# Transformer layer with two attentions and a routed top-two expert feed-forward

A Trainium2 kernel in raw Bass, and a series of changes to it. Each change is traced through the code, then its result is given.

Python code builds one instruction list per engine: `run` adds one to the engine's semaphore and returns a token, and `wait` queues a wait for a token returned earlier. In the cross-attention part each group of four heads takes 32 steps `(h, mt)`: TensorE writes scores into banks 0 to 2, ScalarE writes their exponentials into one of four `probs` buffers, and TensorE accumulates numerators in bank 6. GpSimd adds each odd step's buffer into the even one, and `denominators` accumulates those sums in bank 7 two steps later, driven by `pending` and `clock`. Meanwhile `maxima` issues pieces of `max_pass` for the next group, and `shift_pass` turns the result into extra rows of `q_stack`. `probs_free`, `bank_free` and `q_free` hold tokens that guard reuse.

## The inputs

The reference program's inputs, by name, type and shape:

~~~text
x: float32 [2, 1024, 512]
ctx_1024: float32 [2, 2048, 512]
L0_attn_Wq: float32 [512, 512]
L0_attn_bq: float32 [512]
L0_attn_Wk: float32 [512, 512]
L0_attn_bk: float32 [512]
L0_attn_Wv: float32 [512, 512]
L0_attn_bv: float32 [512]
L0_attn_Wo: float32 [512, 512]
L0_attn_bo: float32 [512]
L0_xattn_wq: float32 [512, 512]
L0_xattn_wk: float32 [512, 512]
L0_xattn_wv: float32 [512, 512]
L0_xattn_wo: float32 [512, 512]
L0_xattn_bo: float32 [512]
L0_ffn_router_w: float32 [512, 8]
L0_ffn_router_b: float32 [8]
L0_ffn_w1: float32 [8, 512, 1024]
L0_ffn_b1: float32 [8, 1024]
L0_ffn_w2: float32 [8, 1024, 512]
L0_ffn_b2: float32 [8, 512]
~~~

## The kernel

This version passes the check below. Parts that the changes do not touch are left out, as marked.

~~~python
import numpy as np
from contextlib import ExitStack
import concourse.bass as bass
from concourse import mybir
F32 = mybir.dt.float32
F32R = mybir.dt.float32r
I32 = mybir.dt.int32
U32 = mybir.dt.uint32
ALU = mybir.AluOpType
ACT = mybir.ActivationFunctionType
AX = mybir.AxisListType
P = 128
B, T, M, D = 2, 1024, 2048, 512
H, DH = 16, 32
HG = P // DH
NG = H // HG
NC = D // P
NT = T // P
NTOK = B * T
MT = M // P
HALF = 512
NH = T // HALF
E, F, TOPK = 8, 1024, 2
NF = F // P
CAP = -(-5 * NTOK * TOPK // (4 * E))
NS = CAP // P
SLOTS = E * CAP
SCALE = float(DH) ** -0.5
EPS = 1e-5
STK = 3 * DH
SHIFT = 2
RSQRT_MAGIC = 0x5F3759DF
class Engine:
    def __init__(self, handle, sem):
        self.handle, self.sem, self.count, self.queue, self.seen = handle, sem, 0, [], {}
    def wait(self, *tokens):
        for token in tokens:
            if token is None:
                continue
            sem, value = token
            if self.seen.get(id(sem), 0) < value:
                self.seen[id(sem)] = value
                self.queue.append((None, (sem, value), {}, None, 0))
    def quiet(self, fn, *args, **kw):
        self.queue.append((fn, args, kw, None, 0))
    def run(self, fn, *args, **kw):
        self.count += 1
        self.queue.append((fn, args, kw, self.sem, 1))
        return (self.sem, self.count)
    def then(self, fn, *args, **kw):
        if self.count:
            self.wait((self.sem, self.count))
        return self.run(fn, *args, **kw)
    def dma(self, stream, out, in_, **kw):
        stream.count += 16
        self.queue.append((self.handle.dma_start, (out, in_), kw, stream.sem, 16))
        return (stream.sem, stream.count)
    def indirect(self, stream, **kw):
        stream.count += 16
        self.queue.append((self.handle.indirect_dma_start, (), kw, stream.sem, 16))
        return (stream.sem, stream.count)
    def last(self):
        return (self.sem, self.count) if self.count else None
    def emit(self):
        for fn, args, kw, sem, by in self.queue:
            if fn is None:
                self.handle.wait_ge(*args)
            elif sem is None:
                fn(*args, **kw)
            else:
                fn(*args, **kw).then_inc(sem, by)
class Stream:
    def __init__(self, sem):
        self.sem, self.count = sem, 0
    def all(self):
        return (self.sem, self.count) if self.count else None
def program(nc, t):
    ctx = ExitStack()
    with ctx:
        def sem(name):
            return ctx.enter_context(nc.semaphore(name))
# ... lines 82 to 88 left out
        def stream(name):
            streams.append(Stream(sem(name)))
            return streams[-1]
        def streams_of(name, n):
            return [stream(f"{name}{i}") for i in range(n)]
        def sb(scope, name, shape, dt=F32):
            return scope.enter_context(nc.sbuf_tensor(name, shape, dt))
        V, S, G = nc.vector, nc.scalar, nc.gpsimd
        q_parts = nc.dram_tensor("q_parts", (B, H, 2, DH, T), F32).ap()
        k_parts = nc.dram_tensor("k_parts", (B, H, 2, DH, M), F32).ap()
        v_rows = nc.dram_tensor("v_rows", (B, NG, P, MT, P), F32).ap()
        x1_rows = nc.dram_tensor("x1_rows", (NTOK, D), F32).ap()
        x2_rows = nc.dram_tensor("x2_rows", (NTOK + P, D), F32).ap()
        y_rows = nc.dram_tensor("y_rows", (NTOK + P, D), F32).ap()
        slot_table = nc.dram_tensor("slot_table", (SLOTS + P, 2), I32).ap()
        pairs = [ctx.enter_context(nc.psum_tensor(f"banks{2 * i}", [P, 2, HALF], F32)) for i in range(4)]
        bank_free = [None] * 8
        def bank(i):
            return pairs[i // 2][:, i % 2, :]
        def accumulate(out, operands, start=True, stop=True):
            for n, (lhsT, rhs) in enumerate(operands):
                first, last = start and n == 0, stop and n == len(operands) - 1
                issue = pe.run if n == len(operands) - 1 else pe.quiet
                done = issue(nc.tensor.matmul, out, lhsT, rhs, start=first, stop=last)
            return done
        identity = sb(ctx, "identity", [P, P])
        same_head = sb(ctx, "same_head", [P, P])
# ... lines 116 to 139 left out
        def rsqrt_of_variances(n):
            var, a, b, y = mean_var[:, 0:n, 1], rs_a[:, 0:n], rs_b[:, 0:n], rs_y[:, 0:n]
            dve.then(V.tensor_scalar, a, var, EPS, None, ALU.add)
            dve.then(V.tensor_scalar, y.bitcast(I32), a.bitcast(I32), 1, None, ALU.logical_shift_right)
            dve.then(V.tensor_scalar, y.bitcast(I32), y.bitcast(I32), -1.0, float(RSQRT_MAGIC), ALU.mult, ALU.add)
            dve.then(V.tensor_scalar, a, a, -0.5, None, ALU.mult)
            for _ in range(4):
                dve.then(V.tensor_tensor, b, y, y, ALU.mult)
                dve.then(V.tensor_tensor, b, b, a, ALU.mult)
                done = dve.then(V.scalar_tensor_tensor, y, b, 1.5, y, ALU.add, ALU.mult)
            return done
        def tile_statistics(row, n):
            dve.then(V.bn_stats, stats[:, :], row)
            return dve.then(V.bn_aggr, mean_var[:, n, :], stats[:, :])
        def normalise(out, row, n):
            return dve.run(V.tensor_scalar, out, row, mean_var[:, n, 0:1], rs_y[:, n:n + 1],
                           ALU.subtract, ALU.mult)
        def join(*extra):
            ends = [x.last() for x in engines] + [s.all() for s in streams] + list(extra)
            for engine in engines:
                engine.wait(*ends)
# ... lines 161 to 163 left out
        with ExitStack() as scope:
# ... lines 165 to 187 left out
            def load_weight(name, src):
                return sp.dma(w_in[name], weights[name][:, :, :], t[src].rearrange("(c p) n -> p c n", p=P))
            ready = {}
            xt_ready = [None] * B
# ... lines 192 to 207 left out
            def next_bank():
                nonlocal turn
                i = turn % 8
                turn += 1
                pe.wait(bank_free[i])
                return i
            exp_free = [None, None]
            for b in range(B):
# ... lines 216 to 221 left out
                for n in range(NT):
# ... lines 223 to 229 left out
                    bank_free[i] = a
                    c_ = dve.then(V.tensor_scalar, low[s][:, :], pre[s][:, :], 0.0, None, ALU.min)
                    act.wait(c_, exp_free[s])
                    ex = act.run(S.activation, exped[s][:, :], low[s][:, :], ACT.Exp)
# ... lines 234 to 245 left out
                for g in range(NG):
# ... lines 247 to 252 left out
                    kv_ready = bank_free[i] = dve.run(V.tensor_scalar, kv[:, g, P:P + HG], head_of[:, :],
                                                      bank(i)[:, P:P + 1], None, ALU.mult)
                for h in range(NH):
                    for g in range(NG):
                        s = g % 2
# ... lines 258 to 262 left out
                        lo_ = dve.run(V.tensor_scalar, low[s][:, :], bank(i), bq_col[:, g:g + 1], 0.0,
                                      ALU.add, ALU.min)
                        act.wait(lo_, exp_free[s])
                        act.run(S.activation, exped[s][:, :], low[s][:, :], ACT.Exp)
# ... lines 267 to 347 left out
        with ExitStack() as scope:
# ... lines 349 to 361 left out
            def load_ctx(n):
                if n < len(chunks):
                    b, mc = chunks[n]
                    sp.wait(ctx_free[n % 2])
                    ctx_ready[n] = sp.dma(ctx_in[n % 2], ctx_t[n % 2][:, :, :],
                                          t["ctx_t"][b][:, mc * HALF:(mc + 1) * HALF]
                                          .rearrange("(c p) m -> p c m", p=P))
# ... lines 369 to 399 left out
        with ExitStack() as scope:
            k_stack = [sb(scope, f"k_stack{i}", [P, HG, M], F32R) for i in range(2)]
            q_stack = [sb(scope, f"q_stack{i}", [P, HG, T], F32R) for i in range(2)]
            v_grp = [sb(scope, f"v_grp{i}", [P, MT, P]) for i in range(2)]
            NP = 4
            probs = [sb(scope, f"probs{i}", [P, HG, HALF]) for i in range(NP)]
            heads_t = sb(scope, "heads_t", [P, NG, T])
            xwo = sb(scope, "xwo_t", [P, NC, D])
# ... lines 408 to 427 left out
            KCH = M // HALF
            k_in = [streams_of(f"k_in{i}_", KCH) for i in range(2)]
            q_in = [streams_of(f"q_in{i}_", NH) for i in range(2)]
            shift_in = streams_of("shift_in", 2)
            v_in = streams_of("v_in", 2)
# ... lines 433 to 436 left out
            pe.wait(*one_rows)
            def load_k(n, c, free=None):
                if n >= len(groups):
                    return
                b, g = groups[n]
                src = k_parts[b, g * HG:(g + 1) * HG, :, :, c * HALF:(c + 1) * HALF]
                dst = k_stack[n % 2][:, :, c * HALF:(c + 1) * HALF].bitcast(F32)
                sp.wait(free)
                sp.dma(k_in[n % 2][c], dst[0:2 * DH], src.rearrange("j l r m -> (l r) j m"))
                k_ready[n, c] = sp.dma(k_in[n % 2][c], dst[2 * DH:STK], src[:, 0].rearrange("j r m -> r j m"))
            def load_q(n, h, free=None):
                if n >= len(groups):
                    return
                b, g = groups[n]
                src = q_parts[b, g * HG:(g + 1) * HG, :, :, h * HALF:(h + 1) * HALF]
                dst = q_stack[n % 2][:, :, h * HALF:(h + 1) * HALF].bitcast(F32)
                sp.wait(free)
                sp.dma(q_in[n % 2][h], dst[0:DH], src[:, 0].rearrange("j r m -> r j m"))
                q_ready[n, h] = sp.dma(q_in[n % 2][h], dst[DH:STK], src.rearrange("j l r m -> (l r) j m"))
            def load_v(n, free=None):
                if n >= len(groups):
                    return
                b, g = groups[n]
                sp.wait(free)
                v_ready[n] = sp.dma(v_in[n % 2], v_grp[n % 2][:, :, :], v_rows[b, g])
            NUM, DEN = 6, 7
            class Ring:
                def __init__(self, *banks):
                    self.banks, self.turn = banks, 0
                def __call__(self):
                    i = self.banks[self.turn % len(self.banks)]
                    self.turn += 1
                    pe.wait(bank_free[i])
                    return i
            next_score_bank, next_s_bank = Ring(0, 1, 2), Ring(3, 4, 5)
            def max_pass(n):
# ... lines 473 to 484 left out
            shift_taken = [None]
            def shift_pass(n):
                dve.wait(shift_taken[0])
                dve.then(V.tensor_reduce, neg_max[:, :, :], max4[:, :, :, :], AX.X, ALU.max)
                dve.then(V.tensor_scalar, neg_max[:, :, :], neg_max[:, :, :], -1.0, None, ALU.mult)
                dve.then(V.tensor_copy, max_hi[:, :, :], neg_max[:, :, :])
                dve.then(V.tensor_copy, max_parts[:, :, 0, :], max_hi[:, :, :].bitcast(F32))
                parts_ready = dve.then(V.tensor_tensor, max_parts[:, :, 1, :], neg_max[:, :, :],
                                       max_hi[:, :, :].bitcast(F32), ALU.subtract)
                pe.wait(parts_ready)
                for h in range(NH):
                    i = next_s_bank()
                    for q in range(HALF // P):
                        nt = h * (HALF // P) + q
                        done = accumulate(bank(i)[0:SHIFT * HG, q * P:(q + 1) * P],
                                          [(max_parts[:, nt, :, :].rearrange("p l j -> p (l j)"), identity[:, :])])
                    act.wait(done, shift_in[(n - 1) % 2].all())
                    rows = bank_free[i] = act.run(S.activation, shift_rows[:, h * HALF:(h + 1) * HALF],
                                                  bank(i)[0:SHIFT * HG, :], ACT.Copy)
                shift_taken[0] = done
                sp.wait(rows, q_free[n % 2])
                for part in range(SHIFT):
                    shift_ready[n] = sp.dma(shift_in[n % 2], q_stack[n % 2][STK + part:STK + part + 1, :, :].bitcast(F32),
                                            shift_rows[part * HG:(part + 1) * HG, :].bitcast(F32))
            q_free = [None, None]
            probs_free = [None] * NP
            probs_turn = 0
            heads_free = None
            xwo_ready = sp.dma(xwo_in, xwo[:, :, :], t["xwo_t"].rearrange("(c p) n -> p c n", p=P))
            xwo_ready = sp.dma(xwo_in, xbo_row[:, :], t["L0_xattn_bo"].partition_broadcast(P))
            for n in range(2):
                for h in range(NH):
                    load_q(n, h)
                for c in range(KCH):
                    load_k(n, c)
                load_v(n)
            for _ in max_pass(0):
                pass
            shift_pass(0)
            def project_rows(b):
                sp.wait(x2_out.all(), dve.last())
# ... lines 526 to 539 left out
                dve.wait(rsqrt_of_variances(NT))
                logit_bank = DEN
                pe.wait(bank_free[DEN])
                x2t_free = [None, None]
                for n in range(NT):
                    x2_ready = normalise(y_nat[:, n, :], y_nat[:, n, :], n)
                    pe.wait(x2_ready)
                    i = next_s_bank()
                    for c in range(NC):
                        issue = pe.run if c == NC - 1 else pe.quiet
                        done = issue(nc.tensor.transpose, bank(i)[:, c * P:(c + 1) * P],
                                     y_nat[:, n, c * P:(c + 1) * P], identity[:, :])
                    act.wait(done, x2t_free[n % 2])
                    xt = bank_free[i] = act.run(S.activation, x2_t[n % 2][:, :, :].rearrange("p c n -> p (c n)"),
                                                bank(i), ACT.Copy)
                    pe.wait(xt)
                    x2t_free[n % 2] = logits_done = accumulate(
                        bank(logit_bank)[:, n * E:(n + 1) * E],
                        [(x2_t[n % 2][:, c, :], router_w[:, c, :]) for c in range(NC)])
                sp.wait(x2_ready)
                for rows in (x2_rows, y_rows):
                    sp.dma(x2_out, rows[b * T:(b + 1) * T, :].rearrange("(n p) d -> p n d", p=P), y_nat[:, :, :])
                def per_tile(x):
                    return x[:, :].unsqueeze(2).to_broadcast([P, NT, E])
                def per_expert(x):
                    return x[:, :].unsqueeze(1).to_broadcast([P, NT, E])
                def third(x, k):
                    return x[:, :, k:k + 1].to_broadcast([P, NT, E])
                dve.wait(logits_done)
                bank_free[DEN] = dve.then(V.tensor_tensor, lg[:, :, :],
                                          bank(DEN)[:, 0:NT * E].rearrange("p (n e) -> p n e", n=NT),
                                          per_expert(router_bias), ALU.add)
                dve.then(V.reduce_max, col["max"][:, :], lg[:, :, :], AX.X)
                lg_ready = dve.then(V.tensor_tensor, lg[:, :, :], lg[:, :, :], per_tile(col["max"]), ALU.subtract)
                act.wait(lg_ready)
                ex_ready = act.run(S.activation, ex8[:, :, :], lg[:, :, :], ACT.Exp)
                dve.wait(ex_ready)
                dve.then(V.reduce_sum, col["sum"][:, :], ex8[:, :, :], AX.X)
                dve.then(V.reciprocal, col["r"][:, :], col["sum"][:, :])
                pr_ready = dve.then(V.tensor_tensor, pr[:, :, :], ex8[:, :, :], per_tile(col["r"]), ALU.mult)
                dve.wait(pr_ready)
                for n in range(NT):
                    top_done = dve.run(V.max, top8[:, n, :], pr[:, n, :])
                dve.wait(top_done)
                for n in range(NT):
                    dve.run(V.max_index, idx8[:, n, :], top8[:, n, :], pr[:, n, :])
                dve.then(V.tensor_copy, idxf[:, :, :], idx8[:, :, :])
                dve.then(V.tensor_tensor, oh0[:, :, :], per_expert(expert_no), third(idxf, 0), ALU.is_equal)
                dve.then(V.tensor_tensor, oh1[:, :, :], per_expert(expert_no), third(idxf, 1), ALU.is_equal)
                ms_ready = dve.then(V.tensor_tensor, ms[:, :, :], oh0[:, :, :], oh1[:, :, :], ALU.add)
                pe.wait(ms_ready, bank_free[DEN])
                for n in range(NT):
                    k = (b * NT + n) % 2
                    pe.wait(dve.last())
                    ranks_done = accumulate(bank(DEN)[:, n * E:(n + 1) * E],
                                            [(earlier[:, :], ms[:, n, :]), (ones[:, :], before[k][:, :])])
                    dve.wait(ranks_done)
                    dve.then(V.tensor_tensor, before[1 - k][:, :], before[k][:, :], ms[:, n, :], ALU.add)
                rank = bank(DEN)[:, 0:NT * E].rearrange("p (n e) -> p n e", n=NT)
                dve.wait(ranks_done)
                dve.then(V.tensor_scalar, kp[:, :, :], rank, float(CAP), None, ALU.is_lt)
                bank_free[DEN] = dve.then(V.tensor_tensor, sv[:, :, :], rank, per_expert(expert_base), ALU.add)
                dve.then(V.tensor_tensor, col["s"][:, :], top8[:, :, 0], top8[:, :, 1], ALU.add)
                dve.then(V.tensor_scalar, col["s"][:, :], col["s"][:, :], 1e-9, None, ALU.max)
                dve.then(V.reciprocal, col["r"][:, :], col["s"][:, :])
                tiles = slice(b * NT, (b + 1) * NT)
                for k, oh in enumerate((oh0, oh1)):
                    dve.then(V.tensor_tensor, tmp[:, :, :], oh[:, :, :], sv[:, :, :], ALU.mult)
                    dve.then(V.reduce_sum, col["slot"][:, :], tmp[:, :, :], AX.X)
                    dve.then(V.tensor_tensor, tmp[:, :, :], oh[:, :, :], kp[:, :, :], ALU.mult)
                    dve.then(V.reduce_sum, col["k"][:, :], tmp[:, :, :], AX.X)
                    dve.then(V.tensor_scalar, col["slot"][:, :], col["slot"][:, :], dump_slot[:, :], None,
                             ALU.subtract)
                    dve.then(V.tensor_tensor, col["slot"][:, :], col["slot"][:, :], col["k"][:, :], ALU.mult)
                    dve.then(V.tensor_scalar, col["slot"][:, :], col["slot"][:, :], dump_slot[:, :], None, ALU.add)
                    dve.then(V.tensor_copy, slot_i[:, tiles, k], col["slot"][:, :])
                    dve.then(V.tensor_tensor, entry[:, tiles, k, 1].bitcast(F32), top8[:, :, k], col["r"][:, :],
                             ALU.mult)
                    entry_ready = dve.then(V.tensor_copy, entry[:, tiles, k, 0], token_id[:, tiles])
                pool.wait(entry_ready, scratch_init.all())
                for n in range(b * NT, (b + 1) * NT):
                    for k in range(TOPK):
                        pool.wait(table_out.all())
                        pool.indirect(table_out, out=slot_table,
                                      out_offset=bass.IndirectOffsetOnAxis(ap=slot_i[:, n, k:k + 1], axis=0),
                                      in_=entry[:, n, k, :], in_offset=None)
                return heads_done
            divisions = []
            PIECE = HALF // 8
            def divide(pieces):
                nonlocal heads_ready
                for _ in range(min(pieces, len(divisions))):
                    copied, g, h, q = divisions.pop(0)
                    dve.wait(copied, heads_free)
                    cols = slice(q * PIECE, (q + 1) * PIECE)
                    dve.run(V.reciprocal, den_c[:, cols], den_c[:, cols])
                    heads_ready = dve.then(V.tensor_tensor, heads_t[:, g, h * HALF + q * PIECE:h * HALF + (q + 1) * PIECE],
                                           num_c[:, cols], den_c[:, cols], ALU.mult)
            pending = []
            clock = 0
            def denominators(until):
                while pending and pending[0][0] <= until:
                    _, q, summed, mt, g, h = pending.pop(0)
                    pe.wait(summed)
                    if mt == 1:
                        pe.wait(bank_free[DEN])
                    for j in range(HG):
                        den_done = accumulate(bank(DEN)[j * DH:(j + 1) * DH, :],
                                              [(ones[:, 0:DH], probs[q][:, j, :])],
                                              start=mt == 1, stop=mt == MT - 1)
                    probs_free[q] = (den_done,)
                    if mt == MT - 1:
                        act.wait(den_done, heads_ready)
                        bank_free[DEN] = copied = act.run(S.activation, den_c[:, :], bank(DEN), ACT.Copy)
                        divisions.extend((copied, g, h, q) for q in range(HALF // PIECE))
            heads_ready = None
            for n, (b, g) in enumerate(groups):
                ks, qs, vs = k_stack[n % 2], q_stack[n % 2], v_grp[n % 2]
                ahead = max_pass(n + 1) if n + 1 < len(groups) else None
                todo = KCH * NT * HG if ahead else 0
                steps = [(h, mt) for h in range(NH) for mt in range(MT)]
                FIRST, LAST = 0, 28
                issued = 0
                allowed = 0
                def maxima(count=1):
                    nonlocal issued, ahead
                    while ahead and count and issued < allowed:
                        next(ahead)
                        issued += 1
                        count -= 1
                    if ahead and issued == todo:
                        for _ in ahead:
                            pass
                        shift_pass(n + 1)
                        ahead = None
                def scores(h, mt):
                    nonlocal probs_turn
                    p = probs_turn % NP
                    probs_turn += 1
                    pe.wait(k_ready[n, mt * P // HALF], q_ready[n, h], shift_ready[n])
                    act.wait(*(probs_free[p] or ()))
                    for j in range(HG):
                        i = next_score_bank()
                        done = accumulate(bank(i), [(ks[0:STK + SHIFT, j, mt * P:(mt + 1) * P],
                                                     qs[0:STK + SHIFT, j, h * HALF:(h + 1) * HALF])])
                        act.wait(done)
                        exp_done = bank_free[i] = act.run(S.activation, probs[p][:, j, :], bank(i), ACT.Exp,
                                                          scale=SCALE)
                        if j % 2:
                            maxima()
                    return p, exp_done, done
                current = scores(*steps[0])
                for s, (h, mt) in enumerate(steps):
                    p, exp_done, _ = current
                    denominators(clock)
                    if ahead:
                        allowed = min(todo, -(-todo * (s + 1 - FIRST) // (LAST - FIRST)))
                    if s + 1 < len(steps):
                        following = scores(*steps[s + 1])
                        h2, mt2 = steps[s + 1]
                        if h2 == NH - 1 and mt2 % (HALF // P) == HALF // P - 1:
                            load_k(n + 2, mt2 * P // HALF, following[2])
                    if s == MT - 1:
                        load_q(n + 2, 0, following[2])
                    pe.wait(exp_done, v_ready[n])
                    if mt == 0:
                        pe.wait(bank_free[NUM])
                    for j in range(HG):
                        num_done = accumulate(bank(NUM)[j * DH:(j + 1) * DH, :],
                                              [(vs[:, mt, j * DH:(j + 1) * DH], probs[p][:, j, :])],
                                              start=mt == 0, stop=mt == MT - 1)
                    maxima(2)
                    if mt % 2 == 0:
                        even = p, num_done
                    else:
                        pool.wait(exp_done, even[1])
                        summed = pool.run(G.tensor_tensor, probs[even[0]][:, :, :], probs[even[0]][:, :, :],
                                          probs[p][:, :, :], ALU.add)
                        probs_free[p] = (num_done, summed)
                        pending.append((clock + 2, even[0], summed, mt, g, h))
                    maxima(2)
                    divide(1)
                    if mt == MT - 1:
                        divide(len(divisions))
                        act.wait(num_done, heads_ready)
                        bank_free[NUM] = act.run(S.activation, num_c[:, :], bank(NUM), ACT.Copy)
                    clock += 1
                    current = following
                q_free[n % 2] = current[2]
                load_q(n + 2, 1, current[2])
                load_v(n + 2, num_done)
                if g == NG - 1:
                    denominators(clock + 3)
                    divide(len(divisions))
                    heads_free = project_rows(b)
            join()
        y_add, out_done = stream("y_add"), streams_of("out_done", 2)
        with ExitStack() as scope:
            w1s = [sb(scope, f"w1s{i}", [P, NC, F]) for i in range(2)]
            w2s = [sb(scope, f"w2s{i}", [P, NF, D]) for i in range(2)]
            b2s = [sb(scope, f"b2s{i}", [P, D]) for i in range(2)]
            b1c = sb(scope, "b1c", [P, E, NF])
            table = sb(scope, "table", [P, E * NS, 2], I32)
            tok = sb(scope, "tok", [P, E * NS], U32)
            xg = [sb(scope, f"xg{i}", [P, D]) for i in range(2 * NS)]
            xe_t = [sb(scope, f"xe_t{i}", [P, NC, CAP]) for i in range(2)]
            hid_t = sb(scope, "hid_t", [P, NF, CAP])
            eo = [sb(scope, f"eo{i}", [P, D]) for i in range(3)]
            w_in = streams_of("we_in", 2)
            b1_in, table_in = stream("b1_in"), stream("table_in")
            xg_in = streams_of("xg_in", 2 * NS)
            w_ready, xg_ready = {}, {}
            w_free = [None, None]
            def load_expert(e):
                if e < E:
                    sp.wait(*(w_free[e % 2] or ()))
                    sp.dma(w_in[e % 2], w1s[e % 2][:, :, :], t["L0_ffn_w1"][e].rearrange("(c p) f -> p c f", p=P))
                    sp.dma(w_in[e % 2], w2s[e % 2][:, :, :], t["L0_ffn_w2"][e].rearrange("(c p) d -> p c d", p=P))
                    w_ready[e] = sp.dma(w_in[e % 2], b2s[e % 2][:, :], t["L0_ffn_b2"][e].partition_broadcast(P))
            table_ready = sp.dma(table_in, table[:, :, :].rearrange("p (e i) w -> p e i w", e=E),
                                 slot_table[0:SLOTS, :].rearrange("(e p i) w -> p e i w", p=P, i=NS))
            b1_ready = sp.dma(b1_in, b1c[:, :, :], t["b1_cols"])
            load_expert(0)
            load_expert(1)
            dve.wait(table_ready)
            tok_ready = dve.run(V.tensor_copy, tok[:, :], table[:, :, 0])
            pool.wait(tok_ready)
            act.wait(b1_ready)
            xg_free = [None] * (2 * NS)
            def gather(e):
                if e < E:
                    for i in range(NS):
                        s = (e % 2) * NS + i
                        pool.wait(xg_free[s])
                        xg_ready[e, i] = pool.indirect(
                            xg_in[s], out=xg[s][:, :], out_offset=None, in_=x2_rows,
                            in_offset=bass.IndirectOffsetOnAxis(ap=tok[:, e * NS + i:e * NS + i + 1], axis=0))
            TB, HB, OB = (4, 5), (0, 1), (6, 7)
            t_turn = 0
            xe_ready = {}
            def transposes(e):
                nonlocal t_turn
                if e >= E:
                    return
                for i in range(NS):
                    s = (e % 2) * NS + i
                    k = TB[t_turn % 2]
                    t_turn += 1
                    pe.wait(xg_ready[e, i], bank_free[k])
                    for c in range(NC):
                        issue = pe.run if c == NC - 1 else pe.quiet
                        done = issue(nc.tensor.transpose, bank(k)[:, c * P:(c + 1) * P],
                                     xg[s][:, c * P:(c + 1) * P], identity[:, :])
                    xg_free[s] = done
                    dve.wait(done)
                    xe_ready[e] = bank_free[k] = dve.run(V.tensor_copy, xe_t[e % 2][:, :, i * P:(i + 1) * P],
                                                         bank(k).rearrange("p (c n) -> p c n", c=NC))
            gather(0)
            gather(1)
            transposes(0)
            eo_turn = 0
            eo_free = [None] * 3
            HC = CAP // 2
            for e in range(E):
                xe, w1e, w2e = xe_t[e % 2], w1s[e % 2], w2s[e % 2]
                pe.wait(w_ready[e], xe_ready[e])
                for f in range(NF):
                    pr_ = HB[f % 2]
                    pe.wait(bank_free[2 * pr_])
                    for c in range(NC):
                        for h in range(2):
                            issue = pe.run if (c, h) == (NC - 1, 1) else pe.quiet
                            done = issue(nc.tensor.matmul, pairs[pr_][:, h, 0:HC], w1e[:, c, f * P:(f + 1) * P],
                                         xe[:, c, h * HC:(h + 1) * HC], start=c == 0, stop=c == NC - 1)
                    act.wait(done)
                    hid_ready = bank_free[2 * pr_] = bank_free[2 * pr_ + 1] = act.run(
                        S.activation, hid_t[:, f, :].rearrange("p (h n) -> p h n", h=2), pairs[pr_][:, :, 0:HC],
                        ACT.Gelu, bias=b1c[:, e, f:f + 1])
                gather(e + 2)
                transposes(e + 1)
                pe.wait(hid_ready)
                for i in range(NS):
                    k = OB[i % 2]
                    pe.wait(bank_free[k])
                    done = accumulate(bank(k), [(hid_t[:, f, i * P:(i + 1) * P], w2e[:, f, :]) for f in range(NF)])
                    s = eo_turn % 3
                    eo_turn += 1
                    dve.wait(done, w_ready[e], eo_free[s])
                    bank_free[k] = dve.run(V.tensor_tensor, eo[s][:, :], bank(k), b2s[e % 2][:, :], ALU.add)
                    eo_ready = dve.then(V.tensor_scalar, eo[s][:, :], eo[s][:, :],
                                        table[:, e * NS + i, 1:2].bitcast(F32), None, ALU.mult)
                    pool.wait(eo_ready, y_add.all())
                    eo_free[s] = pool.indirect(
                        y_add, out=y_rows, in_=eo[s][:, :], in_offset=None, compute_op=ALU.add,
                        out_offset=bass.IndirectOffsetOnAxis(ap=tok[:, e * NS + i:e * NS + i + 1], axis=0))
                w_free[e % 2] = (done, eo_ready)
                act.wait(done)
                load_expert(e + 2)
            added = y_add.all()
            join()
        with ExitStack() as scope:
            yf = sb(scope, "y_final", [P, B * NT, D])
            y_in2 = streams_of("yf_in", 4)
            Q4 = B * NT // 4
            for q in range(4):
                rows = y_rows[q * Q4 * P:(q + 1) * Q4 * P, :].rearrange("(n p) d -> p n d", p=P)
                sp.wait(added)
                sp.dma(y_in2[q], yf[:, q * Q4:(q + 1) * Q4, :], rows)
            out_flat = t["out"].rearrange("b s d -> (b s) d")
            for q in range(4):
                dve.wait(y_in2[q].all())
                for n in range(Q4):
                    dve.then(V.bn_stats, stats[:, :], yf[:, q * Q4 + n, :])
                    dve.then(V.bn_aggr, mean_var[:, n, :], stats[:, :])
                dve.wait(rsqrt_of_variances(Q4))
                for n in range(Q4):
# ... lines 856 to 862 left out
        def _(_eng):
            pe.emit()
        @block.vector
        def _(_eng):
            dve.emit()
        @block.scalar
        def _(_eng):
            act.emit()
        @block.gpsimd
        def _(_eng):
            pool.emit()
        @block.sync
        def _(_eng):
            sp.emit()
def kernel(**inputs):
# ... lines 878 to 897 left out
    arrays["expert_no"] = np.tile(np.arange(E, dtype=f32), (P, 1))
    arrays["expert_base"] = np.tile(np.arange(E, dtype=f32) * CAP, (P, 1))
# ... lines 900 to 902 left out
    init[:SLOTS, 0] = NTOK + np.tile(np.repeat(lane, NS), E)
# ... lines 904 to 906 left out
    for name, a in arrays.items():
        t[name] = nc.dram_tensor(f"in_{name}", a.shape, mybir.dt.from_np(a.dtype), kind="ExternalInput").ap()
        ins[f"in_{name}"] = a
    t["out"] = nc.dram_tensor("out_0", (B, T, D), F32, kind="ExternalOutput").ap()
    program(nc, t)
    r = _run(nc, [ins], core_ids=[0])
    return r.results[0]["out_0"]
~~~

## The check

Each version is built for the chip and then run in the instruction-level simulator with its race detector on. The run must end, and the outputs must be finite and agree with the reference within bounds. A version can fail by a data race (a PSUM bank conflict among them), a semaphore race, a deadlock, NaN or inf, wrong values, a read of memory that it has not written, or a refusal by the build. The simulator fills memory that was never written with NaN and refuses most reads of bytes that still belong to an earlier tile.

## Change 1, to the kernel above

~~~diff
--- before.py
+++ after.py
@@ -701,9 +701,19 @@
                             load_k(n + 2, mt2 * P // HALF, following[2])
                     if s == MT - 1:
                         load_q(n + 2, 0, following[2])
+                    if ahead and s >= FIRST:
+                        target = min(todo, -(-todo * (s + 1 - FIRST) // (LAST - FIRST)))
+                        while issued < target:
+                            next(ahead)
+                            issued += 1
+                        if issued == todo:
+                            for _ in ahead:
+                                pass
+                            shift_pass(n + 1)
+                            ahead = None
                     pe.wait(exp_done, v_ready[n])
                     if mt == 0:
-                        pe.wait(bank_free[NUM])
+                        pe.wait(bank_free[NUM], bank_free[DEN])
                     for j in range(HG):
                         num_done = accumulate(bank(NUM)[j * DH:(j + 1) * DH, :],
                                               [(vs[:, mt, j * DH:(j + 1) * DH], probs[p][:, j, :])],
~~~

The change issues max_pass(n + 1) pieces in a catch-up block before the numerator matmuls, finishing with shift_pass(n + 1) there if all are issued, and adds bank_free[DEN] to the wait at mt == 0. Two things are to be checked: whether ahead and issued stay consistent between this block and maxima, and whether pe can always reach the token in bank_free[DEN] without blocking the instruction that raises it.

`maxima` declares `nonlocal issued, ahead`, so the block and `maxima` change the same two variables. `todo` is 4 * 8 * 4 = 128, and `target` repeats the expression that set `allowed` in the same step. After the block `issued` equals `allowed`, so the later `maxima(2)` calls issue nothing. Step 26 ends at 124. In step 27 the two calls inside `scores` reach 126, and the block issues the last two, runs `shift_pass(n + 1)` and sets `ahead = None`. Every later test of `ahead` is false, so `shift_ready[n + 1]` is set once, with steps 28 to 31 still to come.

At `mt == 0` on clock c, the last entry of the batch's previous half, if there is one, has key c + 1 and is still pending; at a batch's first half nothing is pending. `bank_free[DEN]` names an instruction queued earlier: the ScalarE copy queued 15 steps before, the `sv` addition of `project_rows`, or an earlier stage's reader. Each was queued before this wait, and itself waits only on tokens returned earlier still, so no circle can close. The wait at `mt == 1` remains and takes the newest token.

Verdict: it passes the check.

Result: the version passed the check.

## Change 2, to the kernel above

~~~diff
--- before.py
+++ after.py
@@ -672,35 +672,32 @@
                             pass
                         shift_pass(n + 1)
                         ahead = None
-                def scores(h, mt):
-                    nonlocal probs_turn
-                    p = probs_turn % NP
-                    probs_turn += 1
+                def scores(h, mt, p, heads):
                     pe.wait(k_ready[n, mt * P // HALF], q_ready[n, h], shift_ready[n])
                     act.wait(*(probs_free[p] or ()))
-                    for j in range(HG):
+                    for j in heads:
                         i = next_score_bank()
                         done = accumulate(bank(i), [(ks[0:STK + SHIFT, j, mt * P:(mt + 1) * P],
                                                      qs[0:STK + SHIFT, j, h * HALF:(h + 1) * HALF])])
                         act.wait(done)
                         exp_done = bank_free[i] = act.run(S.activation, probs[p][:, j, :], bank(i), ACT.Exp,
                                                           scale=SCALE)
-                        if j % 2:
-                            maxima()
+                    maxima()
                     return p, exp_done, done
-                current = scores(*steps[0])
+                def next_probs():
+                    nonlocal probs_turn
+                    probs_turn += 1
+                    return (probs_turn - 1) % NP
+                current = scores(*steps[0], next_probs(), range(HG))
                 for s, (h, mt) in enumerate(steps):
                     p, exp_done, _ = current
                     denominators(clock)
+                    maxima()
                     if ahead:
                         allowed = min(todo, -(-todo * (s + 1 - FIRST) // (LAST - FIRST)))
                     if s + 1 < len(steps):
-                        following = scores(*steps[s + 1])
-                        h2, mt2 = steps[s + 1]
-                        if h2 == NH - 1 and mt2 % (HALF // P) == HALF // P - 1:
-                            load_k(n + 2, mt2 * P // HALF, following[2])
-                    if s == MT - 1:
-                        load_q(n + 2, 0, following[2])
+                        p_next = next_probs()
+                        scores(*steps[s + 1], p_next, range(HG // 2))
                     pe.wait(exp_done, v_ready[n])
                     if mt == 0:
                         pe.wait(bank_free[NUM])
@@ -708,7 +705,14 @@
                         num_done = accumulate(bank(NUM)[j * DH:(j + 1) * DH, :],
                                               [(vs[:, mt, j * DH:(j + 1) * DH], probs[p][:, j, :])],
                                               start=mt == 0, stop=mt == MT - 1)
-                    maxima(2)
+                    maxima()
+                    if s + 1 < len(steps):
+                        following = scores(*steps[s + 1], p_next, range(HG // 2, HG))
+                        h2, mt2 = steps[s + 1]
+                        if h2 == NH - 1 and mt2 % (HALF // P) == HALF // P - 1:
+                            load_k(n + 2, mt2 * P // HALF, following[2])
+                    if s == MT - 1:
+                        load_q(n + 2, 0, following[2])
                     if mt % 2 == 0:
                         even = p, num_done
                     else:
~~~

The change splits each step's scores call into two halves of the heads, one before and one after the numerator matmuls, and redistributes the maxima calls. Two things are to be checked: whether exp_done and done from the second half cover both halves for pe, load_k and load_q, and whether the maxima calls issue all todo pieces before the next group's scores needs shift_ready.

`next_probs()` is called once per step, so both halves write the same `probs[p_next]`. The first call's tokens are dropped; the second call's belong to head 3. All four `Exp` instructions count on one ScalarE semaphore, and the Trainium skill's PSUM page calls that queue strict FIFO, so head 3's `exp_done` covers heads 0 to 2 for `pe.wait(exp_done, v_ready[n])`. The TensorE page says matmuls complete in program order, so `following[2]` covers every earlier read of the K chunk and of Q half 0 before `load_k` and `load_q` overwrite them. `denominators(clock)` still runs before the first half, so an even slot's `probs_free` already holds `den_done`.

After `allowed` is set, the calls in a step issue up to 1 + 1 + 1 + 2 = 5 pieces. `allowed` grows by 128 / 28 per step, rounded up in total, which is 4 or 5. `issued` thus meets `allowed` in each step and reaches 128 in step 27, where `shift_pass(n + 1)` sets `shift_ready[n + 1]`, four steps before the group ends.

Verdict: it passes the check.

Result: the version passed the check.

## Change 3, on top of change 2

~~~diff
--- before.py
+++ after.py
@@ -691,8 +691,6 @@
                 current = scores(*steps[0], next_probs(), range(HG))
                 for s, (h, mt) in enumerate(steps):
                     p, exp_done, _ = current
-                    denominators(clock)
-                    maxima()
                     if ahead:
                         allowed = min(todo, -(-todo * (s + 1 - FIRST) // (LAST - FIRST)))
                     if s + 1 < len(steps):
~~~

The change removes denominators(clock) and one maxima call from the start of each step, leaving denominators(clock + 3) after a batch's last group. Two things are to be checked: whether each sum in probs[q] stays intact until its denominator matmuls read it, and whether num_c and den_c belong to the same g and h when divide combines them.

The entry made in step 1 has key 3 and names `probs[0]`, into which GpSimd adds `probs[1]`. Only `denominators` pops it and sets `probs_free[0]`, and the one remaining call stands under `if g == NG - 1`. In step 3 of the first group `next_probs()` returns 0 again, `probs_free[0]` is still `None`, and `act.wait(*(probs_free[p] or ()))` queues nothing. The addition's token is in `probs_free[1]`, which `scores` reads one step later, and no `pe.wait(summed)` has been queued. The first `Exp` for step 4 waits only for its score matmul. It overwrites `probs[0]` with nothing ordering it after the GpSimd addition into that buffer.

`num_c` is a second fault. ScalarE copies bank 6 into it at every `mt == MT - 1`, eight times per batch, while `divisions` stays empty until the late call. `divide` then combines all 64 pieces with the last half's `num_c`, and eight copies into `den_c` precede the first division. That happens at clock 128; the unordered write to `probs[0]` is met at clock 3.

Verdict: it fails with a data race.

Result: the version failed with a data race.

~~~text
RaceCondition: Single-core race (core 0)
WRITE(probs0) without proper synchronization with prior op WRITE(probs0) which is Pool instruction #36, but this WRITE is only synchronized with Pool instructions through #35.
Prior Instruction I-15731 :  PL TensorTensor wait:S[pe_done]>=395 out=[dt.float32@probs0_set:[[2048, 128], [1, 2048]]] in=[dt.float32@probs0_set:[[2048, 128], [1, 2048]], dt.float32@probs1_set:[[2048, 128], [1, 2048]]] op=AluOpType.add  update:S[pool_done]++1
Current Instruction I-13210 : ACT Activation wait:S[pe_done]>=427 out=[dt.float32@probs0_set:[[2048, 128], [1, 512]]] in=[dt.float32@banks0_set+512:[[1024, 128], [1, 512]], 0, 0.1767766952966369, 0] func=ActivationFunctionType.Exp  update:S[act_done]++1
~~~
